# A change to a kernel

A Trainium2 kernel in raw Bass. Each change is traced through the code before it is run; then its result is given, and at the end why.

## The inputs

The reference program's inputs, by name, type and shape:

~~~text
L0_attn_target: float32 [1, 2048, 128]
L0_attn_w_qkv: float32 [128, 384]
L0_attn_w_proj: float32 [128, 128]
L0_attn_b_proj: float32 [128]
L0_attn_ln_gamma: float32 [128]
L0_attn_ln_beta: float32 [128]
L0_ffn_cn_w1: float32 [128, 128]
L0_ffn_cn_b1: float32 [128]
L0_ffn_cn_w2: float32 [128, 64]
L0_ffn_cn_b2: float32 [64]
L0_ffn_cn_w3: float32 [64, 32]
L0_ffn_cn_b3: float32 [32]
L0_ffn_cn_w4: float32 [32, 1]
L0_ffn_cn_b4: float32 [1]
L0_ffn_gc_w1: float32 [128, 64]
L0_ffn_gc_b1: float32 [64]
L0_ffn_gc_w2: float32 [64, 32]
L0_ffn_gc_b2: float32 [32]
L0_ffn_gc_w3: float32 [32, 1]
L0_ffn_gc_b3: float32 [1]
L0_ffn_adaptive_range: float32 [1]
L1_attn_w_qkv: float32 [128, 384]
L1_attn_b_qkv: float32 [384]
L1_attn_a_q: float32 [8, 16]
L1_attn_b_q: float32 [16, 8]
L1_attn_a_v: float32 [8, 16]
L1_attn_b_v: float32 [16, 8]
L1_attn_w_proj: float32 [128, 128]
L1_attn_b_proj: float32 [128]
L1_ffn_router: float32 [128, 8]
L1_ffn_experts_gate: float32 [8, 128, 64]
L1_ffn_experts_up: float32 [8, 128, 64]
L1_ffn_experts_down: float32 [8, 64, 128]
L1_ffn_shared_gate: float32 [128, 128]
L1_ffn_shared_up: float32 [128, 128]
L1_ffn_shared_down: float32 [128, 128]
~~~

## The kernel

This version passes the check below. Parts that the changes do not touch are left out, as marked.

~~~python
import itertools
import math
import numpy as np
import concourse.bass as bass
from concourse import mybir
from contextlib import ExitStack
fp32 = mybir.dt.float32
bf16 = mybir.dt.bfloat16
ALU = mybir.AluOpType
ACT = mybir.ActivationFunctionType
AX = mybir.AxisListType
P = 128
N = 2048
CW = 512
NC = N // CW
TW = 128
NT = N // TW
TPC = CW // TW
# ... lines 19 to 22 left out
HEADS = 16
HD = P // HEADS
PAIRS = HEADS // 2
SCALE = float(HD) ** -0.5
# ... lines 27 to 29 left out
HALF = 64
# ... lines 31 to 34 left out
SUB = HALF // HEADS
VC, VW = 32, 16
HALF_CW = CW // 2
# ... lines 38 to 41 left out
def chunk(t, c):
    return t[:, c * CW:(c + 1) * CW]
def tile(t, i):
    return t[:, i * TW:(i + 1) * TW]
class Names:
    def __init__(self, nc, stack, prefix):
        self.nc, self.stack, self.prefix = nc, stack, prefix
    def sem(self, name):
        return self.stack.enter_context(self.nc.semaphore(f"{self.prefix}_{name}"))
# ... lines 51 to 54 left out
class Constants:
# ... lines 56 to 59 left out
    def __init__(self, nc, n, dram, k):
# ... lines 61 to 67 left out
        k["var_of"] = n.sb("var_of", [P, TPC, 32], fp32)
        k["row_of"] = n.sb("row_of", [32, TPC, TW], fp32)
# ... lines 70 to 81 left out
        k["spread"] = n.sb("spread", [HALF, SUB, HEADS, HD], fp32)
        k["maxparts"] = n.sb("maxparts", [P, TPC, P], bf16)
        k["q_all"] = n.sb("q_all", [P, PAIRS, N], bf16)
        k["k_all"] = n.sb("k_all", [P, PAIRS, N], bf16)
# ... lines 86 to 89 left out
        self.x_in = [n.sem(f"x_in{c}") for c in range(NC)]
        self.early_in, self.lora_in, self.late_in = n.sem("early_in"), n.sem("lora_in"), n.sem("late_in")
        self.filled, self.made, self.cleared = n.sem("filled"), n.sem("made"), n.sem("cleared")
    ROWS_MADE, IDENT_MADE, CLEARED = 2, 3, 6
    def sp(self, sp):
        k, dram = self.k, self.dram
        for c in range(NC):
            sp.dma_start(chunk(k["x"], c), chunk(dram["x"], c)).then_inc(self.x_in[c], 16)
        for name in self.EARLY:
            sp.dma_start(k[name][:, :], dram[name]).then_inc(self.early_in, 16)
        for name in self.LORA:
            whole = k[name][:, :, :] if len(dram[name].shape) == 3 else k[name][:, :]
            sp.dma_start(whole, dram[name]).then_inc(self.lora_in, 16)
        for name in self.LATE:
            sp.dma_start(k[name][:, :], dram[name]).then_inc(self.late_in, 16)
        for name in ("e_gate", "e_up"):
            sp.dma_start(k[name][:, :, :], dram[name].rearrange("e h d -> h e d")).then_inc(self.late_in, 16)
        sp.dma_start(k["e_down"][:, :, :], dram["e_down"].rearrange("(g e) d h -> (e d) g h", e=2)).then_inc(self.late_in, 16)
    def sp_halves(self, sp):
        k = self.k
        sp.wait_ge(self.made, self.IDENT_MADE)
        for half, whole in (("ident_h", "identb"), ("hide_q", "mask_q")):
            for j in range(2):
                for h in range(2):
                    sp.dma_start(k[half][HALF * j:HALF * j + HALF, h, :], k[whole][HALF * h:HALF * h + HALF, -TW:])\
                        .then_inc(self.late_in, 16)
    EARLY_IN, LORA_IN, LATE_IN = 16 * len(EARLY), 16 * len(LORA), 16 * (len(LATE) + 3 + 8)
    def dve(self, dve):
# ... lines 118 to 125 left out
        for u in range(TPC):
            nc.vector.memset(k["var_of"][:, u, u:u + 1], 1.0 / P)
        for j in range(2):
            nc.vector.memset(k["max_ones"][HALF * j + MAXROW:HALF * j + MAXROW + 3, :], 1.0).then_inc(self.filled, 1)
        nc.vector.memset(k["v_op"][:, :, :, :], 0.0).then_inc(self.filled, 1)
        dve.wait_ge(self.filled, 4)
        nc.vector.memset(k["v_op"][:, :, :, HD:HD + 1], 1.0).then_inc(self.filled, 1)
    FILLED = 5
    def pool(self, pool):
# ... lines 135 to 143 left out
        pool.affine_select(out=k["row_of"][:, :, :], in_=k["row_of"][:, :, :], compare_op=ALU.not_equal, fill=1.0,
                           base=0, pattern=[[-1, TPC], [0, TW]], channel_multiplier=1).then_inc(made, 1)
# ... lines 146 to 161 left out
        for w, firsts in enumerate((Q_ROWS, K_ROWS)):
            for p, starts in firsts.items():
                for r in starts:
                    out = k["select"][:, w, p, :, :].rearrange("p a (j r) -> p a j r", j=2)[:, :, :, r:r + HD]
                    pool.tensor_copy(out, rows).then_inc(made, 1)
        pool.wait_ge(made, self.SELECT_MADE)
        for j in range(2):
            pool.wait_ge(cleared, 2 + j)
            pool.memset(k["k_all"][HALF * j + MAXROW:HALF * j + MAXROW + 3, :, :].bitcast(fp32), TWO_ONES).then_inc(cleared, 1)
# ... lines 171 to 174 left out
        pool.affine_select(out=k["spread"][:, :, :, :], in_=k["spread"][:, :, :, :], compare_op=ALU.is_equal,
                           fill=0.0, base=0, pattern=[[-1, SUB], [-SUB, HEADS], [0, HD]], channel_multiplier=1)
# ... lines 177 to 185 left out
class Norm:
    def __init__(self, nc, n, ps, k):
        self.nc, self.ps, self.k = nc, ps, k
        self.std = k["std"]
        self.mean_ready, self.centred, self.squared = n.sem("mean_ready"), n.sem("centred"), n.sem("squared")
        self.var_ready, self.std_ready, self.inverted = n.sem("var_ready"), n.sem("std_ready"), n.sem("inverted")
        self.spread, self.out = n.sem("spread"), n.sem("out")
# ... lines 193 to 195 left out
    def pe_var(self, pe, i, c, bank):
        pe.wait_ge(self.squared, NC * i + c + 1)
        for u in range(TPC):
            mm = pe.matmul(self.ps[0:32, bank, 0:TW], self.k["var_of"][:, u, :], tile(self.k["sq"], TPC * c + u),
                           start=(u == 0), stop=(u == TPC - 1))
        mm.then_inc(self.var_ready, 1)
    def pe_spread(self, pe, i, c, bank):
        pe.wait_ge(self.inverted, NC * i + c + 1)
        for u in range(TPC):
# ... lines 205 to 237 left out
class Coupled:
    SUMS, GLOBAL, LORA = 7, 7, 6
    def __init__(self, nc, n, ps, k, norm, ln, x_done, earlier):
        first = earlier is None
        self.nc, self.ps, self.k, self.norm, self.ln, self.x_done, self.first = nc, ps, k, norm, ln, x_done, first
# ... lines 243 to 249 left out
        if earlier is None:
            self.summed, self.halves = n.sem("summed"), n.sem("halves")
            self.g_mm, self.g_act, self.scal = n.sem("g_mm"), n.sem("g_act"), n.sem("scal")
            self.w1_done, self.h1_ready, self.w2_done = n.sem("w1_done"), n.sem("h1_ready"), n.sem("w2_done")
            self.h2_ready, self.w3_done, self.h3_ready = n.sem("h2_ready"), n.sem("w3_done"), n.sem("h3_ready")
            self.w4_done, self.th_ready = n.sem("w4_done"), n.sem("th_ready")
            self.turned_in = [n.sem(f"turned_in{c}") for c in range(NC)]
            self.base_ready, self.step_ready, self.updated = n.sem("base_ready"), n.sem("step_ready"), n.sem("updated")
        else:
            self.summed, self.halves = earlier.summed, earlier.halves
            self.g_mm, self.g_act, self.scal = earlier.g_mm, earlier.g_act, earlier.scal
            self.w1_done, self.h1_ready, self.w2_done = earlier.w1_done, earlier.h1_ready, earlier.w2_done
            self.h2_ready, self.w3_done, self.h3_ready = earlier.h2_ready, earlier.w3_done, earlier.h3_ready
            self.w4_done, self.th_ready, self.turned_in = earlier.w4_done, earlier.th_ready, earlier.turned_in
            self.base_ready, self.step_ready, self.updated = earlier.base_ready, earlier.step_ready, earlier.updated
        self.use = 0 if earlier is None else 1
        self.start, self.end = CYCLES * self.use, CYCLES * self.use + CYCLES
        if first:
            self.bd_mm, self.bd_ready = n.sem("bd_mm"), n.sem("bd_ready")
            self.w_mm, self.bias_ready = n.sem("w_mm"), n.sem("bias_ready")
# ... lines 270 to 275 left out
    def pe(self, pe, begun):
# ... lines 277 to 296 left out
        if self.first:
            pe.wait_ge(k["constants"].early_in, Constants.EARLY_IN)
        for s in range(self.start, self.end):
# ... lines 300 to 305 left out
            if s > self.start:
# ... lines 307 to 314 left out
                if self.first and s == self.start + 1:
# ... lines 316 to 341 left out
            if self.first:
# ... lines 343 to 349 left out
        if self.first:
# ... lines 351 to 353 left out
    def sp(self, sp):
        for s in range(self.start, self.end):
            for c in range(NC):
                if s > self.start:
                    sp.wait_ge(self.updated, NC * (s - 1) + c + 1)
                else:
                    sp.wait_ge(self.norm.out, NC * self.ln + c + 1)
                for a in range(2):
                    sp.dma_start(chunk(self.turned[HALF * a:HALF * a + HALF, :], c),
                                 chunk(self.xn[HALF - HALF * a:P - HALF * a, :], c)).then_inc(self.turned_in[c], 16)
    def act(self, act):
# ... lines 365 to 372 left out
        def h3(s, g):
            rows = slice(HALF * g, HALF * g + HALF)
# ... lines 375 to 383 left out
        if self.first:
# ... lines 385 to 461 left out
    def dve(self, dve):
# ... lines 463 to 475 left out
        for s in range(self.start, self.end):
# ... lines 477 to 486 left out
            if self.first and s == self.start + 1:
                self.dve_block_diagonal(dve)
            if self.first and s == self.start + 2:
# ... lines 490 to 494 left out
class Experts:
    def __init__(self, nc, n, ps, k, norm, ln, next_ln):
        self.nc, self.ps, self.k, self.norm, self.ln, self.next_ln = nc, ps, k, norm, ln, next_ln
        self.xn, self.x = k["xn"], k["x"]
        self.routed, self.lg_ready, self.chain, self.exped = n.sem("routed"), n.sem("lg_ready"), n.sem("chain"), n.sem("exped")
        self.parted, self.turned, self.coef_ready = n.sem("parted"), n.sem("turned"), n.sem("coef_ready")
        self.gate_done, self.up_done, self.silued = n.sem("gate_done"), n.sem("up_done"), n.sem("silued")
        self.gated, self.bc_done, self.hid_ready = n.sem("gated"), n.sem("bc_done"), n.sem("hid_ready")
        self.down_done, self.added = n.sem("down_done"), n.sem("added")
# ... lines 504 to 509 left out
    def pe(self, pe, spread_late, before=None):
        ps, k, xn, steps = self.ps, self.k, self.xn, self.steps
        turn = ps[:, self.TURN, :].bitcast(bf16)
        def router(r):
            pe.wait_ge(self.norm.out, NC * self.ln + 2 * r + 2)
            for t in range(2 * TPC * r, 2 * TPC * r + 2 * TPC):
# ... lines 516 to 540 left out
        def transposes(r):
# ... lines 542 to 545 left out
            for t in range(2 * TPC):
                mm = pe.transpose(turn[0:3 * EXPERTS, TW * t:TW * t + TW],
                                  k["parts"][:, 2 * TPC * r + t, :, :].rearrange("p a e -> p (a e)"), k["identb"][:, :])
# ... lines 549 to 562 left out
        if before is not None:
            before.pe_shares(pe, NC - 1, self.BC)
        gate_up(0)
        if before is not None:
            before.pe_project(pe, NC - 1, self.BC)
        gate_up(1)
        if before is None:
# ... lines 570 to 574 left out
        for i in range(len(steps)):
            if i >= 1:
                down(i - 1)
            if i == 1 and before is not None:
# ... lines 579 to 581 left out
            if i == 0 and before is not None:
                norm.pe_var(pe, self.ln, NC - 1, self.BC)
            if i == 1 and before is not None:
# ... lines 585 to 591 left out
            if ln is not None:
# ... lines 593 to 608 left out
    def act(self, act, before=None):
        nc, ps, k = self.nc, self.ps, self.k
        turn = ps[:, self.TURN, :].bitcast(bf16)
        def exponentials(r):
            tiles = slice(2 * TPC * r, 2 * TPC * r + 2 * TPC)
# ... lines 614 to 616 left out
        for i in range(len(self.steps)):
            if i == 5:
                exponentials(1)
            if i == 2 and before is not None:
                self.norm.act_square(act, self.ln, NC - 1)
            if i == 3 and before is not None:
# ... lines 623 to 632 left out
            if self.next_ln is not None:
# ... lines 634 to 639 left out
    def dve(self, dve, before=None):
# ... lines 641 to 648 left out
        def logits(r):
            tiles = slice(2 * TPC * r, 2 * TPC * r + 2 * TPC)
            scores = ps[:, self.TURN - r, 2 * TPC * EXPERTS * r:2 * TPC * EXPERTS * (r + 1)].rearrange("p (t e) -> p t e", e=EXPERTS)
            dve.wait_ge(self.routed, r + 1)
            link(nc.vector.tensor_reduce(top[:, tiles, 0], scores, AX.X, ALU.max))
            nc.vector.tensor_tensor(lg[:, tiles, :], scores, top[:, tiles, :].to_broadcast([P, 2 * TPC, EXPERTS]),
                                    ALU.subtract).then_inc(self.lg_ready, 1)
        def probabilities(r):
            tiles = slice(2 * TPC * r, 2 * TPC * r + 2 * TPC)
# ... lines 658 to 660 left out
            link(nc.vector.tensor_tensor(pr[:, tiles, :], pr[:, tiles, :],
                                         rsum[:, tiles, :].to_broadcast([P, 2 * TPC, EXPERTS]), ALU.mult))
        def best(r, rank_no):
            tiles = slice(2 * TPC * r, 2 * TPC * r + 2 * TPC)
            spread = top[:, tiles, :].to_broadcast([P, 2 * TPC, EXPERTS])
# ... lines 666 to 674 left out
        def split(r):
            tiles = slice(2 * TPC * r, 2 * TPC * r + 2 * TPC)
# ... lines 677 to 712 left out
        if before is not None:
# ... lines 714 to 716 left out
        if before is not None:
            before.dve_add(dve, last, self.BC)
        best(0, 0)
        if before is not None:
# ... lines 721 to 723 left out
        if before is not None:
# ... lines 725 to 728 left out
        if before is not None:
            self.norm.dve_norm(dve, self.ln, last, self.xn, self.BC)
        shared(2)
        if before is not None:
# ... lines 733 to 738 left out
        for i in range(NC, len(steps)):
# ... lines 740 to 753 left out
            if ln is not None:
# ... lines 755 to 765 left out
class Plan:
    AHEAD = 6
    def __init__(self, causal):
        self.causal = causal
        self.windows = [(p, c) for c in range(NC) for p in range(PAIRS)]
        self.count = len(self.windows)
# ... lines 772 to 788 left out
    def keys(self, n):
        return TPC * (self.windows[n][1] + 1) if self.causal else NT
    def fills(self, n):
        c = self.windows[n][1]
        if not self.causal:
            return [(q, j, CW) for j in range(NC) for q in range(TPC)]
        return [(q, j, CW if j < c else TW * (q + 1)) for q in range(TPC) for j in range(c + 1)]
    def first_query(self, n, kt):
        r = kt - TPC * self.windows[n][1]
        return (TW * r, True) if self.causal and r >= 0 else (0, False)
    def with_ends(self, order):
        last = max(i for i, o in enumerate(order) if o[0] == "fill")
        pieces = [("end", c, 2 * phase + half) for phase in range(3)
                  for c in range(NC - 1) for half in range(2)]
# ... lines 803 to 830 left out
    def in_time(self):
# ... lines 832 to 835 left out
        while t < len(self.steps):
# ... lines 837 to 840 left out
            if turn in maxed and (turn < 2 or turn - 1 in begun):
                at_turn = max(maxed[turn] + settle, tensor)
            if n in turned:
                at_step = max(scalar - 0.5, turned[n] + margin, tensor)
            first = min(at_fill, at_turn, at_step)
            if first == at_turn:
                order.append(("turn", turn, 0))
                turned[turn] = first
                tensor = first + 0.6
                scalar = max(scalar, tensor + 0.2) + 0.6
                turn += 1
            elif first == at_fill:
                m, g = self.steps[f]
                width = self.fills(m)[g][2]
                order.append(("fill", m, g))
                own, late = self.fills(m)[g][1] == self.windows[m][1], self.fills(m)[g][0] >= 2
                tensor = first + 0.08 + width / 3500.0 + (0.2 if own and late else 0.0)
                vector = max(vector, tensor + 0.2) + (0.45 if own and not late else 0.11) + 2 * width / 960.0
                f += 1
                if g == self.keys(m) - 1:
                    maxed[m] = vector
                    vector += 0.2
            else:
                q0, _ = self.first_query(n, i)
                order.append(("exp", n, i))
                begun.add(n)
                tensor = first + 0.2 + (CW - q0) / 4500.0 + 0.13 + (CW - q0) / 1200.0
                scalar = max(scalar, first + 0.5) + 0.3 + 2 * (CW - q0) / 1400.0 + 0.4 / self.keys(n)
                t += 1
        assert f == len(self.steps) and turn == self.count
        return order
class Attention:
    ST, SUM, MX = 3, 3, 4
    def __init__(self, nc, n, ps, k, causal, lora, weights, wproj, bproj, into, out_done, done, norm, ln, end_bank, earlier):
        self.nc, self.ps, self.k, self.causal, self.lora = nc, ps, k, causal, lora
        self.plan = Plan(causal)
        self.NP = 12 if causal else 8
        self.weights, self.wproj, self.bproj, self.into, self.out_done = weights, wproj, bproj, into, out_done
        self.done, self.norm, self.ln, self.end_bank = done, norm, ln, end_bank
        self.xn, self.num = k["xn"], k["cen"]
        self.rest = (k["cen"], k["sq"])
        self.bias = (k["bias_q"], k["bk1"])
        plan = self.plan
        diagonal = [t for t, (m, i) in enumerate(plan.steps) if plan.first_query(m, i)[1]]
        self.diagonal = {t: d for d, t in enumerate(diagonal)}
        self.parts_dram = n.dram("parts", [2, 3, P, N], bf16)
        self.sums_dram = n.dram("sums", [HEADS, HD + 1, N], fp32)
        self.built = [(w, pair, 0) for pair in range(3) for w in (1, 0)] if causal else \
            [(1, 0, 0), (0, 0, 0)] + [(1, 0, c) for c in range(1, NC)] + [(0, 0, c) for c in range(1, NC)]
        self.groups = NC if causal else PAIRS
        self.qk_done, self.hi_ready, self.rest_ready = n.sem("qk_done"), n.sem("hi_ready"), n.sem("rest_ready")
        self.mid_ready, self.lo_ready, self.v_done, self.v_ready = (n.sem(f"{name}") for name in
                                                                   ("mid_ready", "lo_ready", "v_done", "v_ready"))
# ... lines 894 to 905 stand in the diff
    LOADED = 16 * 2 * 2 * 6
    def group(self, m):
        pair, c = self.plan.windows[m]
        return c if self.causal else pair
    QK_BANKS = ((0, 1), (3, 0), (3, 0), (2, 3))
    V_BANKS = (2, 1, 1, 3)
    BUILD_BANKS = (1, 2, 0, 2, 0, 1, 2, 3)
    def qk_banks(self, c):
        return (c, NC + c) if self.causal else self.QK_BANKS[c]
    def v_bank(self, c):
        return c if self.causal else self.V_BANKS[c]
    def pe_queries_keys(self, pe, c):
        if not self.causal and c == 1:
            pe.wait_ge(self.rest_ready, 1)
        elif not self.causal and c == 2:
            pe.wait_ge(self.rest_ready, 4)
        elif not self.causal and c == 3:
            pe.wait_ge(self.q_built, 1)
            pe.wait_ge(self.rest_ready, 5)
        k_bank, q_bank = self.qk_banks(c)
        for bank, w in ((k_bank, 1), (q_bank, 0)):
            pe.matmul(self.ps[:, bank, :], self.weights[w], chunk(self.xn, c), start=True, stop=True).then_inc(self.qk_done, 1)
    def pe_values(self, pe, c):
        if self.causal:
            pe.wait_ge(self.rest_ready, 2 * c + 1)
        elif c == 1:
            pe.wait_ge(self.k_built, 1)
        elif c == 2:
            pe.wait_ge(self.v_ready, 2)
        elif c == 3:
            pe.wait_ge(self.rest_ready, 8)
        for t in range(TPC * c, TPC * c + TPC):
            mm = pe.matmul(tile(self.ps[:, self.v_bank(c), :], t % TPC), tile(self.xn, t), self.weights[2], start=True, stop=True,
                           skip_group_check=True)
        mm.then_inc(self.v_done, 1)
    def act_high(self, act, c):
        k_bank, q_bank = self.qk_banks(c)
        for i, bank, w in ((2 * c, k_bank, 1), (2 * c + 1, q_bank, 0)):
            act.wait_ge(self.qk_done, i + 1)
            out = chunk(self.k["part"][:, w, 0, :], c)
            if self.lora:
                self.nc.scalar.activation(out, self.ps[:, bank, :], ACT.Identity, bias=self.bias[w][:, 0:1])\
                    .then_inc(self.hi_ready, 1)
            else:
                self.nc.scalar.activation(out, self.ps[:, bank, :], ACT.Copy).then_inc(self.hi_ready, 1)
    def act_middle(self, act, c):
        for i, w in ((2 * c, 1), (2 * c + 1, 0)):
            act.wait_ge(self.rest_ready, i + 1)
            self.nc.scalar.activation(chunk(self.k["part"][:, w, 1, :], c), chunk(self.rest[w], c), ACT.Copy)\
                .then_inc(self.mid_ready, 1)
    def act_values(self, act, c):
        act.wait_ge(self.v_done, c + 1)
        if self.causal and c == 0:
            act.wait_ge(self.k["constants"].filled, Constants.FILLED)
        self.nc.scalar.activation(self.k["v_op"][:, TPC * c:TPC * c + TPC, :, 0:HD],
                                  self.ps[:, self.v_bank(c), :].rearrange("p (t h d) -> p t h d", h=HEADS, d=HD), ACT.Copy)\
# ... lines 962 to 979 left out
    def pe_build(self, pe, b):
        w, pair, c = self.built[b]
        rows = slice(32 * (pair // 2), 32 * (pair // 2) + 32)
# ... lines 983 to 1005 left out
        for p in range(3):
            mm = pe.matmul(self.ps[:, self.build_bank(b), :], self.k["select"][rows, w, p, pair % 2, :],
                           chunk(self.k["part"][rows, w, p, :], c), start=(p == 0), stop=(p == 2))
        mm.then_inc(self.built_mm, 1)
    def act_build(self, act, b):
        w, pair, c = self.built[b]
# ... lines 1012 to 1014 left out
        source = self.ps[:, self.build_bank(b), :]
        if w == 1:
            self.nc.scalar.activation(chunk(self.k["k_all"][:, pair, :], c), source, ACT.Identity,
                                      bias=self.k["max_ones"][:, 0:1]).then_inc(self.k_built, 1)
        else:
            self.nc.scalar.activation(chunk(self.k["q_all"][:, pair, :], c), source, ACT.Copy).then_inc(self.q_built, 1)
    def dve_build(self, dve, b):
        w, pair, c = self.built[b]
# ... lines 1023 to 1025 left out
        self.nc.vector.tensor_scalar(chunk(self.k["k_all"][:, pair, :], c), self.ps[:, self.build_bank(b), :],
                                     self.k["max_ones"][:, 0:1], None, ALU.add).then_inc(self.k_built, 1)
    def pe_end(self, pe, c, piece):
        bank, half = self.end_bank + c, piece % 2
        cols = slice(HALF_CW * half, HALF_CW * half + HALF_CW)
        own = slice(CW * c + HALF_CW * half, CW * c + HALF_CW * half + HALF_CW)
        if piece < 2:
# ... lines 1033 to 1037 left out
            w = CW // SUB
            for t in range(SUB // 2 * half, SUB // 2 * half + SUB // 2):
                mm = pe.matmul(self.ps[:, bank, w * t:w * t + w], self.k["spread"][:, t, :, :].rearrange("p h d -> p (h d)"),
                               self.k["den"][:, c, :], start=True, stop=True, skip_group_check=True)
            if half:
                mm.then_inc(self.spread, 1)
        elif piece < 4:
            pe.wait_ge(self.normed, c + 1)
            mm = pe.matmul(self.ps[:, bank, cols], self.wproj, self.num[:, own], start=True, stop=True, skip_group_check=True)
            if half:
                mm.then_inc(self.projected, 1)
        else:
            pe.wait_ge(self.out_done, self.done + c + 1)
            mm = pe.matmul(self.ps[:, bank, cols], self.k["mean_of"][:, :], self.into[:, own], start=True, stop=True,
                           skip_group_check=True)
            if half:
                mm.then_inc(self.norm.mean_ready, 1)
    def dve_end(self, dve, c, piece):
# ... lines 1056 to 1060 left out
        elif piece == 5:
            self.norm.dve_centre(dve, self.ln, c, self.into, bank)
            self.norm.dve_square(dve, self.ln, c)
    def pe_loop(self, pe):
        ps, k, plan, causal, ST, SUM, MX, NP = self.ps, self.k, self.plan, self.causal, self.ST, self.SUM, self.MX, self.NP
        q_all, k_all, v_op, maxparts, prob, q_max = (k[name] for name in ("q_all", "k_all", "v_op", "maxparts", "prob", "q_max"))
        diagonal = self.diagonal
        def operands(m):
            pair, c = plan.windows[m]
            if causal and c == 0 and pair < 3:
                pe.wait_ge(self.k_built, pair + 1)
                pe.wait_ge(self.q_built, pair + 1)
            elif causal and (pair == 0 or c == 0):
                pe.wait_ge(self.group_in[c], self.LOADED)
            elif not causal and pair == 0:
                pe.wait_ge(self.q_built, c + 1)
            elif not causal and c == 0:
                pe.wait_ge(self.group_in[pair], self.LOADED)
        def fill(m, f):
            u = plan.fill_no[m, f]
            qt, kc, width = plan.fills(m)[f]
            pair, c = plan.windows[m]
# ... lines 1083 to 1091 left out
            for j in range(2):
                head = slice(HALF * j, HALF * j + HALF)
                mm = pe.matmul(ps[:, MX + 2 * (u % 2) + j, 0:width], q_all[head, pair, q0:q0 + TW],
                               k_all[head, pair, CW * kc:CW * kc + width], start=True, stop=True)
            if causal and kc == c and qt >= 2:
                for h in range(2):
                    for j in range(2):
                        head = slice(HALF * j, HALF * j + HALF)
                        mm = pe.matmul(ps[:, MX + 2 * (u % 2) + j, width - TW:width], k["ident_h"][head, h, :],
                                       k["hide_q"][head, h, :], start=False, stop=True, skip_group_check=True)
            mm.then_inc(self.mx_filled, 1)
        def turn_max(m):
            e = plan.entry["turn", m, 0]
            pair, c = plan.windows[m]
# ... lines 1106 to 1111 left out
            pe.matmul(out, k["identb"][:, :], chunk(q_all[:, pair, :], c), start=True, stop=True)
            pe.wait_ge(self.max_split, 4 * m + 4)
            for qt in range(TPC):
# ... lines 1115 to 1117 left out
        def scores(m, i):
            pair, _ = plan.windows[m]
# ... lines 1120 to 1122 left out
            for j in range(2):
                e = plan.entry["exp", m, i] + j
                head = slice(HALF * j, HALF * j + HALF)
                if e >= ST:
                    pe.wait_ge(self.st_used, e - ST + 1)
                pe.matmul(ps[:, e % ST, q0:CW], k_all[head, pair, TW * i:TW * i + TW], q_max[m % 2][head, q0:CW],
                          start=True, stop=True).then_inc(self.st_filled, 1)
        def sum_values(t):
            m, i = plan.steps[t]
            pair, _ = plan.windows[m]
            if i == 0 and m > 0:
                pe.wait_ge(self.sums_ready, m)
            pe.wait_ge(self.st_used, plan.entry["exp", m, i] + 2)
            if t in diagonal:
                pe.wait_ge(self.prob_masked, diagonal[t] + 1)
            q0, _ = plan.first_query(m, i)
            first = q0 // TW
            for half in range(2):
                for j in range(2):
                    g = 2 * half + j
                    weights = v_op[:, i, 2 * pair + j, :]
                    if causal:
                        own = prob[:, (2 * t + j) % NP, :].rearrange("p (b h e) -> p b h e", b=TPC, h=2)[:, first:TPC, half, :]
                        mm = pe.matmul(ps[VC * g:VC * g + VW, SUM, HALF * first:HALF_CW], weights, own,
                                       start=(i == 0), stop=True, skip_group_check=True)
                    else:
                        own = prob[:, (2 * t + j) % NP, HALF_CW * half:HALF_CW * half + HALF_CW]
                        mm = pe.matmul(ps[VC * g:VC * g + VW, SUM, 0:HALF_CW], weights, own,
                                       start=(i == 0), stop=True, skip_group_check=True)
            mm.then_inc(self.pv_done, 1)
        if causal:
            pe.wait_ge(k["constants"].late_in, Constants.LATE_IN)
        for kind, m, i in plan.order:
            if kind == "fill":
                fill(m, i)
            elif kind == "queries":
                pe.wait_ge(self.stage_norm.out, NC * self.stage_ln + m + 1)
                self.pe_queries_keys(pe, m)
            elif kind == "values":
                self.pe_values(pe, m)
            elif kind == "build":
                self.pe_build(pe, m)
            elif kind == "end":
                self.pe_end(pe, m, i)
            elif kind == "turn":
                turn_max(m)
            else:
                scores(m, i)
                if plan.step_no[m, i] >= plan.delay:
                    sum_values(plan.step_no[m, i] - plan.delay)
        for t in range(len(plan.steps) - plan.delay, len(plan.steps)):
            sum_values(t)
        pe.wait_ge(self.st_used, plan.entries)
        pe.wait_ge(self.mx_used, len(plan.steps))
        pe.wait_ge(self.sums_ready, plan.count)
    def pe_shares(self, pe, c, bank):
        pe.wait_ge(self.inverted, c + 1)
        if self.causal and c == 0:
            pe.wait_ge(self.k["constants"].cleared, Constants.ALL_CLEARED)
        w = CW // SUB
        for t in range(SUB):
            mm = pe.matmul(self.ps[:, bank, w * t:w * t + w], self.k["spread"][:, t, :, :].rearrange("p h d -> p (h d)"),
                           self.k["den"][:, c, :], start=True, stop=True, skip_group_check=True)
        mm.then_inc(self.spread, 1)
    def pe_project(self, pe, c, bank):
# ... lines 1188 to 1196 stand in the diff
        dve.wait_ge(self.projected, c + 1)
        self.nc.vector.scalar_tensor_tensor(out=chunk(self.into, c), in0=self.ps[:, bank, :], scalar=self.bproj,
                                            in1=chunk(self.into, c), op0=ALU.add, op1=ALU.add).then_inc(self.out_done, 1)
    def act_loop(self, act):
        nc, ps, k, plan, ST, SUM, NP = self.nc, self.ps, self.k, self.plan, self.ST, self.SUM, self.NP
        prob, q_max, sums = k["prob"], k["q_max"], k["sums"]
        def keep_sums(m):
# ... lines 1204 to 1209 stand in the diff
                self.act_high(act, m)
                self.act_middle(act, m)
            elif kind == "values":
                self.act_values(act, m)
            elif kind == "build":
                self.act_build(act, m)
                if m == len(self.built) - 1:
                    nc.scalar.activation(k["warm"][:, 2:3], k["eps"][:, :], ACT.Exp)
            elif kind == "turn":
                e = plan.entry["turn", m, 0]
                act.wait_ge(self.st_filled, e + 1)
                if m >= 2:
                    act.wait_ge(self.st_filled, plan.entry["exp", m - 2, plan.keys(m - 2) - 1] + 2)
                nc.scalar.activation(q_max[m % 2][:, :], ps[:, e % ST, :], ACT.Copy).then_inc(self.st_used, 1)
            elif kind == "exp":
                t = plan.step_no[m, i]
                q0, _ = plan.first_query(m, i)
                for j in range(2):
                    e = plan.entry["exp", m, i] + j
                    act.wait_ge(self.st_filled, e + 1)
                    if t >= NP // 2 and j == 0:
                        act.wait_ge(self.pv_done, t - NP // 2 + 1)
                    nc.scalar.activation(prob[:, (2 * t + j) % NP, q0:CW], ps[:, e % ST, q0:CW], ACT.Exp, scale=SCALE)\
                        .then_inc(self.st_used, 1)
                    if m > 0 and i == plan.delay - 1 and j == 0:
                        keep_sums(m - 1)
        keep_sums(plan.count - 1)
    def dve_loop(self, dve):
        nc, ps, k, plan, MX = self.nc, self.ps, self.k, self.plan, self.MX
        blockmax, negmax = k["blockmax"], k["negmax"]
        for kind, m, f in plan.order:
            if kind == "queries":
                self.dve_rest(dve, m)
            elif kind == "end":
                self.dve_end(dve, m, f)
            if kind != "fill":
                continue
            u = plan.fill_no[m, f]
            qt, kc, width = plan.fills(m)[f]
            dve.wait_ge(self.mx_filled, u + 1)
            if self.causal and kc == plan.windows[m][1] and qt < 2:
                for j in range(2):
                    reduce = nc.vector.tensor_tensor_reduce(
                        k["hidden"][:, u % 2, j, 0:width], ps[:, MX + 2 * (u % 2) + j, 0:width],
                        k["mask_q"][:, 2 * TW - width:], 1.0, LOWEST, ALU.add, ALU.max,
                        blockmax[:, m % plan.AHEAD, qt, j, kc:kc + 1])
                reduce.then_inc(self.mx_used, 1)
            else:
                nc.vector.tensor_reduce(blockmax[:, m % plan.AHEAD, qt, :, kc],
                                        ps[:, MX + 2 * (u % 2):MX + 2 * (u % 2) + 2, 0:width], AX.X, ALU.max)\
                    .then_inc(self.mx_used, 1)
            if f == len(plan.fills(m)) - 1:
                dve.wait_ge(self.mx_used, u + 1)
                if m >= plan.AHEAD:
                    dve.wait_ge(self.max_split, 4 * (m - plan.AHEAD + 1))
                blocks = plan.windows[m][1] + 1 if self.causal else NC
                nc.vector.tensor_reduce(negmax[:, m % plan.AHEAD, :, :], blockmax[:, m % plan.AHEAD, :, :, 0:blocks],
                                        AX.X, ALU.max, negate=True).then_inc(self.max_ready, 1)
                if m % PAIRS == PAIRS - 1 and m > PAIRS:
                    self.dve_invert(dve, m // PAIRS - 1)
    def pool_loop(self, pool):
        plan, k, NP = self.plan, self.k, self.NP
# ... lines 1272 to 1274 left out
        def split(m):
            least = negmax[:, m % plan.AHEAD, :, :]
            pool.wait_ge(self.max_ready, m + 1)
            if m > 0:
                pool.wait_ge(self.st_filled, plan.entry["turn", m - 1, 0] + 1)
            pool.tensor_copy(hi, least).then_inc(self.max_split, 1)
            pool.wait_ge(self.max_split, 4 * m + 1)
            pool.tensor_tensor(maxrest[:, :, :], least, hi, ALU.subtract).then_inc(self.max_split, 1)
            pool.wait_ge(self.max_split, 4 * m + 2)
            pool.tensor_copy(mid, maxrest[:, :, :]).then_inc(self.max_split, 1)
            pool.wait_ge(self.max_split, 4 * m + 3)
            pool.tensor_tensor(lo, maxrest[:, :, :], mid, ALU.subtract).then_inc(self.max_split, 1)
        filled, turned, done = -1, -1, 0
        for kind, m, i in plan.order:
            if kind == "fill" and i == plan.keys(m) - 1:
                filled = m
            elif kind == "turn":
                turned = m
            elif kind == "exp" and plan.step_no[m, i] in self.diagonal:
                t = plan.step_no[m, i]
                q0, _ = plan.first_query(m, i)
                own = prob[:, 2 * t % NP:2 * t % NP + 2, q0:q0 + TW]
                pool.wait_ge(self.st_used, plan.entry["exp", m, i] + 2)
                pool.affine_select(out=own, in_=own, compare_op=ALU.is_ge, fill=0.0, base=0,
                                   pattern=[[0, 2], [1, TW]], channel_multiplier=-1).then_inc(self.prob_masked, 1)
            if done <= filled and done <= turned + 1:
                split(done)
                done += 1
    def sp(self, sp):
        k, plan, causal = self.k, self.plan, self.causal
        q_all, k_all, part, sums, den = (k[name] for name in ("q_all", "k_all", "part", "sums", "den"))
        def send_parts(i):
            c, w = i // 2, 1 - i % 2
            cols = slice(CW * c, CW * c + CW)
            sp.wait_ge(self.lo_ready, i + 1)
            sp.dma_start(self.parts_dram[w].rearrange("p r n -> r p n")[:, :, cols], part[:, w, :, cols])\
                .then_inc(self.parts_sent[c if causal else 0], 16)
        def load_group(g):
            first = 3 if causal and g == 0 else 0
            for op, rows, w in ((k_all, K_ROWS, 1), (q_all, Q_ROWS, 0)):
                for j in range(2):
                    for p, starts in rows.items():
                        for r in starts:
                            lo = HALF * j + r
                            if causal:
                                cols = slice(CW * g, CW * g + CW)
                                source = self.parts_dram[w, p].rearrange("(a j d) n -> j d a n", j=2, d=HD)
                                sp.dma_start(op[lo:lo + HD, first:PAIRS, cols], source[j, :, first:PAIRS, cols])\
                                    .then_inc(self.group_in[g], 16)
                            else:
                                row = 2 * HD * g + HD * j
                                sp.dma_start(op[lo:lo + HD, g, :], self.parts_dram[w, p, row:row + HD, :])\
                                    .then_inc(self.group_in[g], 16)
# ... lines 1328 to 1338 stand in the diff
                    else:
                        into = into[:, HALF_CW * half:HALF_CW * half + HALF_CW]
                    sp.dma_start(into, source).then_inc(self.sums_sent[m % 2], 16)
        def load_sums(c):
            cols = slice(CW * c, CW * c + CW)
            for a in range(2):
                sp.wait_ge(self.sums_sent[a], 16 * 4 * (PAIRS // 2) * (c + 1))
            sp.dma_start(den[:, c, :], self.sums_dram[:, HD, cols].rearrange("h (s t) -> h s t", s=SUB))\
                .then_inc(self.shares_in[c], 16)
            sp.dma_start(chunk(self.num, c), self.sums_dram[:, 0:HD, cols]).then_inc(self.shares_in[c], 16)
        if causal:
            sp.wait_ge(k["constants"].cleared, Constants.ROWS_CLEARED)
        for i in range(2 * NC):
            send_parts(i)
            if causal and i == 3:
                sp.wait_ge(self.parts_sent[0], 16 * 2)
                load_group(0)
        if causal:
            sp.wait_ge(self.parts_sent[1], 16 * 2)
            load_group(1)
        else:
            sp.wait_ge(self.parts_sent[0], 16 * 2 * NC)
            for g in (1, 2, 3):
                load_group(g)
        for m in range(plan.count):
            send_sums(m)
            if causal and m in (PAIRS, 2 * PAIRS):
                c = m // PAIRS + 1
                sp.wait_ge(self.parts_sent[c], 16 * 2)
                load_group(c)
# ... lines 1369 to 1375 stand in the diff
        n = Names(nc, stack, "m")
        ps = stack.enter_context(nc.psum_tensor("ps", [P, 8, CW], fp32))
        k = {"x": n.sb("x", [P, N], fp32), "xn": n.sb("xn", [P, N], fp32)}
        x, xn = k["x"], k["xn"]
        k["cen"], k["sq"], k["warm"] = n.sb("cen", [P, N], fp32), n.sb("sq", [P, N], fp32), n.sb("warm", [P, 3], fp32)
        constants = k["constants"] = Constants(nc, n, dram, k)
        part, prob = n.sb("part", [P, 6 * N], bf16), n.sb("prob", [P, 12 * CW], fp32)
        k["part"] = part[:, :].rearrange("p (w t n) -> p w t n", w=2, t=3)
        k["prob"] = prob[:, :].rearrange("p (b n) -> p b n", b=12)
        k["th"], k["base"], k["step"] = (prob[:, N * b:N * b + N] for b in range(3))
        words = part[:, :].bitcast(fp32)
        k["h1"], k["h2"] = words[:, 0:N], words[:, N:N + 2 * CW].rearrange("p (g n) -> p g n", g=2)
        k["h3"] = words[:, N + 2 * CW:N + 3 * CW]
        k["turned"] = words[:, N + 3 * CW:2 * N + 3 * CW]
        k["q_max"] = [n.sb(f"q_max{a}", [P, CW], bf16) for a in range(2)]
        k["blockmax"] = n.sb("blockmax", [P, Plan.AHEAD, TPC, 2, NC], fp32)
        k["negmax"] = n.sb("negmax", [P, Plan.AHEAD, TPC, 2], fp32)
        k["maxrest"] = n.sb("maxrest", [P, TPC, 2], fp32)
        k["sums"] = n.sb("pv", [P, 2, HALF_CW], fp32)
        k["den"] = n.sb("den", [HALF, NC, CW // SUB], fp32)
        for b, name in enumerate(("act_g", "hid_a", "hid")):
            k[name] = prob[:, 2 * CW * b:2 * CW * b + 2 * CW].rearrange("p (g n) -> p g n", g=2)
        k["coefT"] = prob[0:3 * EXPERTS, 6 * CW:8 * CW].bitcast(bf16)
        small = [prob[:, 8 * CW + TW * b:8 * CW + TW * b + TW].rearrange("p (t e) -> p t e", e=EXPERTS) for b in range(8)]
        k["lg"], k["pr"], k["pa"], k["sc"], k["rank"], k["coef"] = small[:6]
        k["one"] = small[6:]
        k["top"], k["rsum"] = n.sb("top", [P, NT, 1], fp32), n.sb("rsum", [P, NT, 1], fp32)
        k["parts"] = n.sb("parts", [P, NT, 3, EXPERTS], bf16)
        A_DONE, B_DONE, C_DONE, E_DONE = (NC * i for i in range(4))
        x_done, att_done, stored = n.sem("x_done"), n.sem("att_done"), n.sem("stored")
        k["std"] = n.sb("std", [32, NC, TW], fp32)
        norm, norm_m = Norm(nc, Names(nc, stack, "n"), ps, k), Norm(nc, Names(nc, stack, "nm"), ps, k)
        LN_M = 0
        LN_A, LN_B, LN_C, LN_D, LN_E, LN_F = range(6)
        ffn_a = Coupled(nc, Names(nc, stack, "af"), ps, k, norm, LN_A, x_done, None)
        wqkv0, wqkv1 = k["wqkv0"], k["wqkv1"]
        att_b = Attention(nc, Names(nc, stack, "ba"), ps, k, True, False,
                          [wqkv0[:, 0:P], wqkv0[:, P:2 * P], wqkv0[:, 2 * P:3 * P]],
                          k["wproj0"][:, :], k["bproj0"][:, 0:1], xn, att_done, 0, norm_m, LN_M, 4, None)
        ffn_c = Coupled(nc, Names(nc, stack, "cf"), ps, k, norm, LN_C, x_done, ffn_a)
        moe_d = Experts(nc, Names(nc, stack, "df"), ps, k, norm, LN_D, LN_E)
        att_e = Attention(nc, Names(nc, stack, "ea"), ps, k, False, True,
                          [k["wl"]["q"][:, :], wqkv1[:, P:2 * P], k["wl"]["v"][:, :]],
                          k["wproj1"][:, :], k["bias_o"][:, 0:1], x, x_done, E_DONE, norm, LN_F, 5, att_b)
        att_b.stage_norm, att_b.stage_ln, att_e.stage_norm, att_e.stage_ln = norm, LN_B, norm, LN_E
        moe_f = Experts(nc, Names(nc, stack, "ff"), ps, k, norm, LN_F, None)
        with nc.Block() as block:
            @block.sync
            def _(sp):
                constants.sp(sp)
                ffn_a.sp(sp)
                constants.sp_halves(sp)
                att_b.sp(sp)
                ffn_c.sp(sp)
                att_e.sp(sp)
                for c in range(NC):
                    sp.wait_ge(moe_f.added, NC + c + 1)
                    sp.dma_start(chunk(out, c), chunk(x, c)).then_inc(stored, 16)
                sp.wait_ge(stored, 16 * NC)
# ... lines 1435 to 1706 left out
def layout(inputs):
# ... lines 1708 to 1726 left out
    for name, a, b in (("q", "L1_attn_a_q", "L1_attn_b_q"), ("v", "L1_attn_a_v", "L1_attn_b_v")):
        at = np.zeros((HEADS, LORA_R, HEADS, HD), np.float32)
        bm = np.zeros((HEADS, LORA_R, HEADS, HD), np.float32)
# ... lines 1730 to 1749 left out
~~~

## The check

Each version is built for the chip and then run in the instruction-level simulator with its race detector on. The run must end, and the outputs must be finite and agree with the reference within bounds. A version can fail by a data race, a semaphore race, a deadlock, NaN or inf, wrong values, a read of memory that it has not written, or a refusal by the build. The simulator fills memory that was never written with NaN and refuses most reads of bytes that still belong to an earlier tile. The race detector takes semaphore waits and drains, with what follows from them, as order. Queue order serves between TensorE's matmuls and transposes, except in the row-tile case below; on another engine it does not order a compute instruction's write after an earlier compute instruction's read, whatever the distance. It also counts as data races, when nothing orders them, two engines on one PSUM bank and 32-partition quadrant, reads included; two matmuls from different row tiles of one tiling mode into one bank and quadrant; and two Pool instructions in which different Q7 cores both read or both write the same 16 partitions, the cores being counted from each operand's start partition. A wait on an engine's compute instruction covers its earlier compute instructions. Most reads of SBUF or PSUM bytes last written under another tensor's name are refused, padding included.

## Change 1, to the kernel above

~~~diff
--- before.py
+++ after.py
@@ -894,12 +894,14 @@
         self.built_mm = n.sem("built_mm")
         self.q_built, self.k_built = n.sem("q_built"), n.sem("k_built")
         self.parts_sent = [n.sem(f"parts_sent{c}") for c in range(NC if causal else 1)]
-        self.group_in = [n.sem(f"group_in{g}") for g in range(self.groups)]
+        self.group_in = {g: n.sem(f"group_in{g}") for g in range(0 if causal else 1, self.groups)}
         self.mx_filled, self.mx_used, self.max_ready = n.sem("mx_filled"), n.sem("mx_used"), n.sem("max_ready")
         self.max_split, self.st_filled, self.st_used = n.sem("max_split"), n.sem("st_filled"), n.sem("st_used")
         self.prob_masked, self.pv_done, self.sums_ready = n.sem("prob_masked"), n.sem("pv_done"), n.sem("sums_ready")
         self.sums_sent = [n.sem(f"sums_sent{a}") for a in range(2)]
-        self.shares_in = [n.sem(f"shares_in{c}") for c in range(NC)] if earlier is None else earlier.shares_in
+        self.sent_before = 0 if earlier is None else 16 * 4 * PAIRS // 2
+        self.shares_sent = [n.sem(f"shares_sent{a}") for a in range(2)] if earlier is None else earlier.shares_sent
+        self.shares_in = [n.sem(f"shares_in{c}") for c in range(NC - 1)] if earlier is None else earlier.shares_in
         self.shares_loaded = 32 if earlier is None else 64
         self.inverted, self.spread = n.sem("inverted"), n.sem("spread")
         self.normed, self.projected = n.sem("normed"), n.sem("projected")
@@ -1188,9 +1190,16 @@
         pe.wait_ge(self.normed, c + 1)
         pe.matmul(self.ps[:, bank, :], self.wproj, chunk(self.num, c), start=True, stop=True).then_inc(self.projected, 1)
     def dve_invert(self, dve, c):
-        dve.wait_ge(self.shares_in[c], self.shares_loaded)
+        if c == NC - 1:
+            for sent in self.shares_sent:
+                dve.wait_ge(sent, self.sent_before + 16 * 4 * PAIRS // 2)
+        else:
+            dve.wait_ge(self.shares_in[c], self.shares_loaded)
         self.nc.vector.reciprocal(self.k["den"][:, c, :], self.k["den"][:, c, :]).then_inc(self.inverted, 1)
     def dve_divide(self, dve, c, bank):
+        if c == NC - 1:
+            for sent in self.sums_sent:
+                dve.wait_ge(sent, 16 * 4 * (PAIRS // 2) * NC)
         dve.wait_ge(self.spread, c + 1)
         self.nc.vector.tensor_tensor(chunk(self.num, c), chunk(self.num, c), self.ps[:, bank, :], ALU.mult).then_inc(self.normed, 1)
     def dve_add(self, dve, c, bank):
@@ -1204,6 +1213,8 @@
             act.wait_ge(self.pv_done, plan.last_step(m) + 1)
             if m >= 2:
                 act.wait_ge(self.sums_sent[m % 2], 16 * 4 * (m // 2))
+            if m >= PAIRS * (NC - 1) + 2:
+                act.wait_ge(self.shares_sent[m % 2], self.sent_before + 16 * 4 * ((m - PAIRS * (NC - 1)) // 2))
             nc.scalar.activation(sums[:, m % 2, :], ps[:, SUM, 0:HALF_CW], ACT.Copy).then_inc(self.sums_ready, 1)
         for kind, m, i in plan.order:
             if kind == "queries":
@@ -1328,11 +1339,38 @@
         def send_sums(m):
             pair, c = plan.windows[m]
             sp.wait_ge(self.sums_ready, m + 1)
+            if c == NC - 1:
+                send_last(m)
+                return
             for half in range(2):
                 for j in range(2):
                     row = VC * (2 * half + j)
                     source = sums[row:row + HD + 1, m % 2, :]
                     into = self.sums_dram[2 * pair + j, :, CW * c:CW * c + CW]
+                    if causal:
+                        source = source.rearrange("r (b e) -> r b e", b=TPC)
+                        into = into.rearrange("r (b h e) -> r b h e", b=TPC, h=2)[:, :, half, :]
+                    else:
+                        into = into[:, HALF_CW * half:HALF_CW * half + HALF_CW]
+                    sp.dma_start(into, source).then_inc(self.sums_sent[m % 2], 16)
+        def send_last(m):
+            pair, c = plan.windows[m]
+            for half in range(2):
+                for j in range(2):
+                    row, head = VC * (2 * half + j) + HD, 2 * pair + j
+                    source = sums[row:row + 1, m % 2, :]
+                    if causal:
+                        source = source.rearrange("r (b e) -> r b e", b=SUB)
+                        into = den[SUB * head:SUB * head + SUB, c, HALF * half:HALF * half + HALF]
+                    else:
+                        first = SUB * head + SUB // 2 * half
+                        source, into = source.rearrange("r (b e) -> r b e", b=SUB // 2), den[first:first + SUB // 2, c, :]
+                    sp.dma_start(into, source).then_inc(self.shares_sent[m % 2], 16)
+            for half in range(2):
+                for j in range(2):
+                    row, head = VC * (2 * half + j), 2 * pair + j
+                    source = sums[row:row + HD, m % 2, :]
+                    into = chunk(self.num[HD * head:HD * head + HD, :], c)
                     if causal:
                         source = source.rearrange("r (b e) -> r b e", b=TPC)
                         into = into.rearrange("r (b h e) -> r b h e", b=TPC, h=2)[:, :, half, :]
@@ -1369,7 +1407,7 @@
             if not causal and m < 2:
                 load_group(2 * m + 4)
                 load_group(2 * m + 5)
-            if m % PAIRS == PAIRS - 1:
+            if m % PAIRS == PAIRS - 1 and m // PAIRS < NC - 1:
                 load_sums(m // PAIRS)
 def macaron(nc, dram, out):
     with ExitStack() as stack:
~~~

### Trace

1. The hunks, in order.
   - `group_in` becomes a dict, with keys 0..3 when causal and 1..7 when not.
   - `sent_before` and a shared pair `shares_sent` are new, and `shares_in` shrinks to three semaphores.
   - `dve_invert` waits on `shares_sent` for c = 3, and `dve_divide` waits on `sums_sent` for c = 3.
   - `keep_sums` gains a wait for m >= 26.
   - `send_sums` hands c = 3 to `send_last`, which copies from `sums` straight into `den[:, 3, :]` and chunk 3 of `num` (`cen`), SBUF to SBUF.
   - `load_sums(3)` is no longer called.

2. `group_in` keys. Is `group_in[0]` ever used when not causal? In `operands`, pair 0 takes `elif not causal and pair == 0`, which waits on `q_built`. `elif not causal and c == 0` therefore sees pair 1..7. The sender calls `for g in (1, 2, 3): load_group(g)`, then for m = 0 groups 4 and 5, and for m = 1 groups 6 and 7. Key 0 is never touched. When causal, `range(0, 4)` covers groups 0..3. No KeyError arises in the printed lines.

3. Semaphore number. The non-causal instance drops one `group_in`. The shared `shares_in` drops one and `shares_sent` adds two. The net change is zero, so the hardware semaphores are no tighter than before.

4. `shares_in` indices. `load_sums` now runs at m = 7, 15, 23, that is c = 0, 1, 2. In `dve_loop`, `dve_invert(dve, m // PAIRS - 1)` runs at m = 15, 23, 31, again c = 0..2. Index 3 is caught by the new branch. Three semaphores suffice. Their values stay 32 for the first instance and 64 for the second, two DMAs each.

5. `shares_sent` counts. Windows with c = 3 are m = 24..31, four per parity. Each sends four DMAs of 16, so 64 per window and 256 per parity. `16 * 4 * PAIRS // 2` = 512 // 2 = 256. For the causal instance DVE waits for 0 + 256. For the later one `sent_before` = 256 and the wait is 512. Both are final totals, so every DMA of that parity must have landed.

6. Can different increments meet a wait? For m = 26, `keep_sums` waits `sent_before + 64 * (2 // 2)` = 64. Window 26 is sent only after `sums_ready` reaches 27, which follows that wait, so only window 24 contributes. For m = 30 the value is 192, from windows 24, 26, 28. The same nesting holds for odd m: 27 waits 64 and 31 waits 192. Across instances, the first one's 256 are awaited by DVE before the later attention starts. The increments are therefore unambiguous.

7. `sums_sent` counts. The tail of `send_last` still ends in `sp.dma_start(into, source).then_inc(self.sums_sent[m % 2], 16)` four times. Hence `keep_sums(26)` waiting 64 * 13 = 832 matches windows 0, 2, ..., 24 (13 windows). `dve_divide` waits 16 * 4 * 4 * 4 = 1024, which is 16 windows times 64, the total. `load_sums(2)` waits 768 at m = 23, before SP issues window 24. That wait can be met only by windows 0..23.

8. Reuse of the `sums` slot. Both readers of slot m % 2 must be finished before ACT writes it again. For m = 24 and 25 the previous users are windows 22 and 23, which go only through `sums_sent`. From m = 26 both semaphores are awaited. At the second instance m = 0 and 1 have no wait inside `keep_sums`. The readers are windows 30 and 31 of the first instance, and DVE has waited for their shares in `dve_invert` and their numerators in `dve_divide`. `normed`, `projected`, `out_done` and all later layers follow from that, down to the second attention's `act_loop`. The slot is ordered by that chain.

9. Indices of the denominators, causal. `row` = 32 * (2 * half + j) + 8 is the sum row. A slot of 256 values holds query 128 b + 64 half + e at position 64 b + e. The source `[1, 4, 64]` goes to `den[4 * head:4 * head + 4, 3, 64 * half:64 * half + 64]`, so partition 4 head + b and column 64 half + e. The old load placed query 128 s + t at partition 4 head + s, column t. These agree.

   Not causal: position x is query 256 half + x. The source `[1, 2, 128]` goes to partitions 4 head + 2 half + b, which is query 128 (2 half + b) + e. These agree too. Heads 0..15 fill all 64 partitions and all 128 columns, so the reciprocal and the `spread` matmuls read nothing unwritten.

10. Indices of the numerators. Rows 32 g .. 32 g + 7 go to `num[8 * head:8 * head + 8]`, chunk 3, split as b, h, e when causal and as halves of 256 otherwise. The old route put head h, row d at partition 8 h + d with the same columns. Values match, and all 128 partitions are covered.

11. Operand legality. The shapes `[1, 4, 64]` and `[4, 64]` differ in rank but both hold 256 elements. `load_sums` already copies `[16, 4, 128]` into `[64, 128]`, so rank equality is not demanded of a DRAM source. Here the source is SBUF: dim 0 is one partition and the later steps stay within its row. The destination steps partitions only in dim 0. That is what the Trainium skill's DMA page requires: the partition comes from dim 0, and later steps stay inside that row. Both sides are fp32, so no cast occurs on the SP queue. The builder's reconciliation of an SBUF source of another rank is not visible, which leaves a small risk.

12. Earlier users of chunk 3 of `cen`. The copy now starts at window 24 rather than after window 31. Can anything still be reading it? It held a `rest` of the split. SP has waited in `send_parts` for `lo_ready` up to 8 before its window loop. The bodies producing `lo` are left out, but window 24 also depends on the loaded group 3 when causal and on all keys otherwise. Inside the loop `dve_centre` runs for "end" pieces, whose c comes from `range(NC - 1)`, so it writes chunks 0..2 only. The ranges are disjoint in bytes.

13. Earlier users of `den[:, 3, :]`. In the first instance the printed lines show none. In the second, the first one's reciprocal and spread matmuls come before its `normed`, hence before the later attention. `dve_invert(2)` at m = 31 touches `den[:, 2, :]` only, while the DMAs write index 3.

14. The removed block. `load_sums(3)` made SP wait for all `sums_sent`, and DVE's `shares_in[3]` wait covered both loads. Now `dve_invert` covers the shares and `dve_divide` waits on both `sums_sent` before touching chunk 3 of `num`; `pe_project` follows `normed`. The next SP work, `ffn_c.sp`, waits on `norm.out`, which depends on these DVE steps. Nothing else read `sums_dram` for c = 3.

15. Deadlock. SP's window sends wait only on `sums_ready`; ACT's added wait is met by DMAs that SP has issued for window m - 2. DVE's waits for c = 3 lie outside `dve_loop`, in the tail. No cycle forms.

16. Weighing. All counts, index maps and reuse waits close. The riskiest new access is ACT's rewrite of a `sums` slot while share copies read it, closed by `act.wait_ge(self.shares_sent[m % 2], ...)`. Next is the early write to `cen`, closed by the `lo_ready` waits in `send_parts`. What remains is unseen tail lines and shape handling in the builder. The forecast is a pass.

Verdict before the run: it passes the check (chance of passing: 87 in 100).

### Result

The version passed the check. It also gave the right result on a Trainium2 chip.

## Why change 1 passed

A near version failed with a semaphore race:

~~~text
SemaphoreRace: Activation (I-18413) waits for semaphore $182 ba_shares_sent >= 64, which can be met by SP (I-390) (incremented it to 16), SP (I-391) (incremented it to 32), SP (I-392) (incremented it to 48), SP (I-393) (incremented it to 64) and also by SP (I-399) (incremented it to 80), SP (I-400) (incremented it to 96), SP (I-401) (incremented it to 112), SP (I-402) (incremented it to 128): on hardware the wait may pass after either.
~~~

From that version to this one (the hunks that bear on the fault; 2 others are left out):

~~~diff
--- before.py
+++ after.py
@@ -900,7 +900,6 @@
         self.prob_masked, self.pv_done, self.sums_ready = n.sem("prob_masked"), n.sem("pv_done"), n.sem("sums_ready")
         self.sums_sent = [n.sem(f"sums_sent{a}") for a in range(2)]
-        self.sent_before = 0 if earlier is None else 16 * 4 * PAIRS
-        self.shares_sent = n.sem("shares_sent") if earlier is None else earlier.shares_sent
-        self.last_sent = n.sem("last_sent") if earlier is None else earlier.last_sent
+        self.sent_before = 0 if earlier is None else 16 * 4 * PAIRS // 2
+        self.shares_sent = [n.sem(f"shares_sent{a}") for a in range(2)] if earlier is None else earlier.shares_sent
         self.shares_in = [n.sem(f"shares_in{c}") for c in range(NC - 1)] if earlier is None else earlier.shares_in
         self.shares_loaded = 32 if earlier is None else 64
@@ -1211,10 +1212,8 @@
         def keep_sums(m):
             act.wait_ge(self.pv_done, plan.last_step(m) + 1)
-            direct = m - 2 - PAIRS * (NC - 1) + 1
-            if direct >= 1:
-                act.wait_ge(self.shares_sent, self.sent_before + 16 * 4 * direct)
-                act.wait_ge(self.last_sent, self.sent_before + 16 * 4 * direct)
-            elif m >= 2:
+            if m >= 2:
                 act.wait_ge(self.sums_sent[m % 2], 16 * 4 * (m // 2))
+            if m >= PAIRS * (NC - 1) + 2:
+                act.wait_ge(self.shares_sent[m % 2], self.sent_before + 16 * 4 * ((m - PAIRS * (NC - 1)) // 2))
             nc.scalar.activation(sums[:, m % 2, :], ps[:, SUM, 0:HALF_CW], ACT.Copy).then_inc(self.sums_ready, 1)
         for kind, m, i in plan.order:
@@ -1367,5 +1366,5 @@
                         first = SUB * head + SUB // 2 * half
                         source, into = source.rearrange("r (b e) -> r b e", b=SUB // 2), den[first:first + SUB // 2, c, :]
-                    sp.dma_start(into, source).then_inc(self.shares_sent, 16)
+                    sp.dma_start(into, source).then_inc(self.shares_sent[m % 2], 16)
             for half in range(2):
                 for j in range(2):
@@ -1378,5 +1377,5 @@
                     else:
                         into = into[:, HALF_CW * half:HALF_CW * half + HALF_CW]
-                    sp.dma_start(into, source).then_inc(self.last_sent, 16)
+                    sp.dma_start(into, source).then_inc(self.sums_sent[m % 2], 16)
         def load_sums(c):
             cols = slice(CW * c, CW * c + CW)
~~~

The place where this most easily breaks is ACT's reuse of a `sums` slot while copies out of it are in flight. Window 26 rewrites the slot that window 24's copies read, and window 25's copies may be in flight too.

The near version counted all direct windows on one `shares_sent`. At m = 26, `direct` is 1, so ACT waited for 64. `keep_sums(25)` comes before that wait and lets SP issue window 25's copies. The message says 64 can be met by I-390 to I-393 and also by I-399 to I-402; these are likely the share copies of windows 24 and 25.

Here `.then_inc(self.shares_sent[m % 2], 16)` separates the parities. Window 26's copies wait for `sums_ready` 27, which follows ACT's wait, so only window 24 can supply the 64. For m = 30 the 192 comes from windows 24, 26 and 28. The numerator copies stay on `sums_sent[m % 2]`: 832 at m = 26 is 13 windows of 64.

The rule is in the message, and the Trainium skill's page "DMA: Bandwidth & Descriptors" states it for the chip: two DMAs in flight on one semaphore can fill each other's count, so one semaphore per in-flight slot. The chip run of this version was right; no chip run of the near version is shown.

The trace in hindsight. Step 8 is loosely worded: `keep_sums` always waits on `pv_done`, and what m = 0 and 1 lack is a wait for the slot's readers. Step 6 decided it: it asked whether different increments can meet a wait and closed it with 64 from window 24 alone, the very point on which the near version failed. Step 7 did the same for `sums_sent` (832 and 1024, both recounted). The result settles step 11's doubt: the build took the one-partition SBUF source of another rank. Step 12 rested on the unseen bodies that produce `lo` and that handle the "end" pieces, and step 15 on the unseen callers of `dve_invert` and `dve_divide` for c = 3; the pass and the one right chip result agree with both.

To carry over. When DMAs out of a double-buffered slot get a new completion semaphore, check that every copy of the other slot that an intermediate wait on it does not count is ordered after that wait or after the increments it counts; one semaphore per slot keeps such a count unambiguous.
